# A change to a kernel

A Trainium2 kernel in raw Bass. Each change is traced through the code before it is run; then its result is given, and at the end why.

## The inputs

The reference program's inputs, by name, type and shape:

~~~text
x: float32 [8, 256, 512]
ctx_2048: float32 [8, 256, 512]
L0_xattn_ssm_kernel: float32 [32, 512]
L0_xattn_D: float32 [32]
L0_ffn_w1: float32 [2048, 512]
L0_ffn_b1: float32 [2048]
L0_ffn_w2: float32 [512, 2048]
L0_ffn_b2: float32 [512]
L1_xattn_context_lens: int32 [1]
L1_xattn_Wq: float32 [512, 512]
L1_xattn_bq: float32 [512]
L1_xattn_gq: float32 [512]
L1_xattn_Wk: float32 [512, 512]
L1_xattn_bk: float32 [512]
L1_xattn_gk: float32 [512]
L1_xattn_Wv: float32 [512, 512]
L1_xattn_bv: float32 [512]
L1_xattn_Wk_img: float32 [512, 512]
L1_xattn_bk_img: float32 [512]
L1_xattn_gk_img: float32 [512]
L1_xattn_Wv_img: float32 [512, 512]
L1_xattn_bv_img: float32 [512]
L1_xattn_Wo: float32 [512, 512]
L1_xattn_bo: float32 [512]
L1_ffn_wa: float32 [512, 16]
L1_ffn_rg: float32 [16, 512, 256]
L1_ffn_rgb: float32 [16, 256]
L1_ffn_rw1: float32 [16, 512, 256]
L1_ffn_rb1: float32 [16, 256]
L1_ffn_rw2: float32 [16, 256, 512]
L1_ffn_rb2: float32 [16, 512]
L1_ffn_sg: float32 [2, 512, 256]
L1_ffn_sgb: float32 [2, 256]
L1_ffn_sw1: float32 [2, 512, 256]
L1_ffn_sb1: float32 [2, 256]
L1_ffn_sw2: float32 [2, 256, 512]
L1_ffn_sb2: float32 [2, 512]
~~~

## The kernel

This version passes the check below. Parts that the changes do not touch are left out, as marked.

~~~python
from contextlib import ExitStack, contextmanager
import numpy as np
import concourse.bass as bass
from concourse import mybir
from concourse.alu_op_type import AluOpType as ALU
ACT = mybir.ActivationFunctionType
AX = mybir.AxisListType
F32 = mybir.dt.float32
BF16 = mybir.dt.bfloat16
I32 = mybir.dt.int32
U32 = mybir.dt.uint32
P = 128
B, S, D = 8, 256, 512
TOK = B * S
NT = TOK // P
DC = D // P
# ... lines 17 to 29 left out
        self.engine, self.sem, self.start, self.n, self.i, self.per = engine, sem, 0, 0, None, 0
# ... lines 31 to 49 left out
        self.nc, self.ins, self.out, self.scratch = nc, ins, out, scratch
        sb = lambda name, shape, dt: ctx.enter_context(nc.sbuf_tensor(name, shape, dt))
        self.x = sb("x_res", [P, NT, D], F32)
        self.ident = sb("ident", [P, P], F32)
# ... lines 54 to 58 left out
        self.vectors = sb("vectors", [P, 24], F32)
        self.w1T = self.w2T = None
        self.open_semaphores, self.semaphores = ExitStack(), []
    def semaphore(self, name):
        self.semaphores.append(self.open_semaphores.enter_context(self.nc.semaphore(name)))
        return self.semaphores[-1]
# ... lines 65 to 68 left out
            def _(pool):
                for s in used:
                    pool.sem_clear(s)
        self.open_semaphores.close()
def stage_constants(k):
    nc = k.nc
    with ExitStack() as ctx:
        taps = ctx.enter_context(nc.sbuf_tensor("taps", [H0, PAD + D], F32))
        forwards = ctx.enter_context(nc.sbuf_tensor("taps_forwards", [H0, D], F32))
        skip = ctx.enter_context(nc.sbuf_tensor("skip", [H0, 1], F32))
        sem = k.semaphore
        zeroed, selected = sem("c_zeroed"), sem("c_selected")
        taps_zeroed, taps_loaded, taps_ready, taps_stored = sem("c_tz"), sem("c_tl"), sem("c_tr"), sem("c_ts")
        block = ctx.enter_context(nc.Block())
# ... lines 83 to 96 left out
        def _(dve):
            dve.memset(taps[:, D:], 0.0).then_inc(taps_zeroed, 1)
            dve.wait_ge(taps_loaded, 32)
            dve.tensor_copy(taps[:, D - 2::-1], forwards[:, 1:]).then_inc(taps_ready, 1)
            dve.tensor_tensor(taps[:, D - 1:D], forwards[:, 0:1], skip[:, :], ALU.add).then_inc(taps_ready, 1)
        @block.sync
        def _(sp):
            sp.dma_start(forwards[:, :], k.ins["L0_xattn_ssm_kernel"]).then_inc(taps_loaded, 16)
            sp.dma_start(skip[:, :], k.ins["L0_xattn_D"].rearrange("(h o) -> h o", o=1)).then_inc(taps_loaded, 16)
            sp.wait_ge(taps_zeroed, 1)
            sp.wait_ge(taps_ready, 2)
            sp.dma_start(k.scratch["taps"], taps[:, :]).then_inc(taps_stored, 16)
            sp.wait_ge(taps_stored, 16)
def stage_ternary_weights(k):
    nc = k.nc
    W = FF * D // P
    HALF = 1024
    with ExitStack() as ctx:
        sb = lambda name, shape, dt: ctx.enter_context(nc.sbuf_tensor(name, shape, dt))
        raw = [sb(f"w_raw{i}", [P, W], F32) for i in range(2)]
# ... lines 117 to 121 left out
        sem = k.semaphore
        loaded = [sem("w_loaded0"), sem("w_loaded1")]
# ... lines 124 to 126 left out
        block = ctx.enter_context(nc.Block())
        GROUPS = W // HALF
# ... lines 129 to 138 left out
        def _(sp):
            sp.dma_start(raw[0][:, :].rearrange("p (a n) -> p a n", n=D),
                         k.ins["L0_ffn_w1"].rearrange("(a p) n -> p a n", p=P)).then_inc(loaded[0], 16)
            sp.dma_start(raw[1][:, :].rearrange("p (a n) -> p a n", n=FF),
                         k.ins["L0_ffn_w2"].rearrange("(a p) n -> p a n", p=P)).then_inc(loaded[1], 16)
# ... lines 144 to 193 left out
        sb = lambda name, shape, dt: ctx.enter_context(nc.sbuf_tensor(name, shape, dt))
        c_in = [sb(f"c_in{i}", [P, D], F32) for i in range(4)]
        xn = [sb(f"xn{i}", [P, D], F32) for i in range(4)]
        stats = sb("t_stats", [P, NT, 6], F32)
        mean = sb("t_mean", [P, NT], F32)
        var = sb("t_var", [P, NT], F32)
        diff = sb("t_diff", [P, NT], F32)
        rstd = sb("t_rstd", [P, NT], F32)
        ps = [ctx.enter_context(nc.psum_tensor(f"ps_tr{i}", [P, D], F32)) for i in range(4)]
        sem = k.semaphore
# ... lines 204 to 206 left out
        var_ready, rstd_ready, xn_ready, xn_used, dve_step = sem("t_var"), sem("t_rstd"), sem("t_xn"), sem("t_xnused"), sem("t_dve")
        block = ctx.enter_context(nc.Block())
# ... lines 209 to 211 left out
        def _(sp):
            for i in range(4):
                sp.dma_start(k.x[:, 4 * i:4 * i + 4, :], x_dram[:, 4 * i:4 * i + 4, :]).then_inc(x_loaded[i], 16)
            with sp.Fori(0, NT // 4) as i:
                for j in range(4):
                    sp.wait_ge(c_used, i * 4 + (j + 1))
                    sp.dma_start(c_in[j][:, :], c_dram[bass.ds(i * (4 * P) + j * P, P), :]).then_inc(c_loaded[j], 16)
# ... lines 219 to 239 left out
        def _(act):
            act.sem_inc(evacuated, 4)
            for n, dst in enumerate((ctxT, qT)):
                with act.Fori(0, NT // 4) as i:
                    for j in range(4):
                        act.wait_ge(transposed, i * 4 + (NT * n + j + 1))
                        act.activation(dst[:, :, bass.ds(i * (4 * P) + j * P, P)],
                                       ps[j][:, :].rearrange("p (c t) -> p c t", c=DC), ACT.Copy).then_inc(evacuated, 1)
# ... lines 248 to 271 left out
        def _(pool):
            pool.wait_ge(var_ready, 1)
            pool.tensor_tensor(rstd[:, :], var[:, :], k.pow_half[:, :], ALU.pow).then_inc(rstd_ready, 1)
# ... lines 275 to 278 left out
        sb = lambda name, shape, dt: ctx.enter_context(nc.sbuf_tensor(name, shape, dt))
# ... lines 280 to 283 left out
        sem = k.semaphore
        toep_loaded = [sem("a_toep0"), sem("a_toep1")]
        kv_ready, conv_done, y_read, prod_ready, reduced = (sem(f"a_{n}") for n in ("kv", "conv", "yread", "prod", "red"))
        block = ctx.enter_context(nc.Block())
# ... lines 288 to 292 left out
        def _(sp):
            with sp.Fori(0, H0 // 2) as i:
                for p in range(2):
                    sp.wait_ge(conv_done, i * 2 + (p + 1))
                    row = taps[bass.ds(i * 2 + p, 1), 0:D]
                    src = bass.AP(tensor=row.tensor, offset=row.offset, ap=[[1, P], [1, D]])
                    sp.dma_start(toep[p][:, :], src).then_inc(toep_loaded[p], 16)
        @block.gpsimd
        def _(pool):
            with pool.Fori(0, H0 // 2) as i:
                for p in range(2):
                    pool.wait_ge(conv_done, i * 2 + (p + 1))
                    for c in range(HD0):
                        n = HD0 - c
                        at = i * (2 * HD0) + (p * HD0 + c)
                        last = pool.tensor_tensor(kv[p][:, :, :, pair_at(c):pair_at(c) + n],
                                                  ctx4[:, :, :, bass.ds(at, 1)].broadcast_to([P, DC, B, n]),
                                                  ctx4[:, :, :, bass.ds(at, n)], ALU.mult)
                    last.then_inc(kv_ready, 1)
# ... lines 312 to 359 left out
        sb = lambda name, shape, dt: ctx.enter_context(nc.sbuf_tensor(name, shape, dt))
        part = [sb(f"e_part{i}", [P, DC, P], F32) for i in range(4)]
        stats = sb("e_stats", [P, NT, 6], F32)
        hi, lo, var, tmp, r1, r2 = (sb(f"e_{n}", [P, NT], F32) for n in ("hi", "lo", "var", "tmp", "r1", "r2"))
        ps = [ctx.enter_context(nc.psum_tensor(f"ps_e{i}", [P, D], F32)) for i in range(4)]
        sem = k.semaphore
        staged, transposed, added, seen, dve_step, var_ready, r_ready = (
            sem(f"e_{n}") for n in ("staged", "transposed", "added", "seen", "dve", "varr", "rr"))
        block = ctx.enter_context(nc.Block())
        @block.gpsimd
        def _(pool):
            with pool.Fori(0, NT // 4) as i:
                for j in range(4):
                    pool.wait_ge(transposed, i * 4 + (j + 1))
                    pool.tensor_copy(part[j][:, :, :], outT[:, :, bass.ds(i * (4 * P) + j * P, P)]).then_inc(staged, 1)
            for n, r in enumerate((r1, r2)):
                pool.wait_ge(var_ready, n + 1)
                pool.tensor_tensor(r[:, :], var[:, :], k.pow_half[:, :], ALU.pow).then_inc(r_ready, 1)
        @block.tensor
        def _(pe):
            pe.sem_inc(transposed, 4)
            with pe.Fori(0, NT // 4) as i:
                for j in range(4):
                    pe.wait_ge(staged, i * 4 + (j + 1))
                    pe.wait_ge(added, i * 4 + (j + 1))
                    for c in range(DC):
                        last = pe.matmul(ps[j][:, c * P:(c + 1) * P], part[j][:, c, :], k.reverse[:, :], start=True, stop=True)
                    last.then_inc(transposed, 1)
# ... lines 388 to 420 left out
def stage_ffn(k, mean, quant, dequant):
    nc = k.nc
    with ExitStack() as ctx:
        sb = lambda name, shape, dt: ctx.enter_context(nc.sbuf_tensor(name, shape, dt))
        b1 = sb("f_b1", [P, FF], F32)
        b2 = sb("f_b2", [P, D], F32)
# ... lines 427 to 434 left out
        NEG_MEAN, VAR, RSTD, AMAX, INV, QUANT, DEQUANT = range(7)
# ... lines 436 to 441 left out
        sem = lambda name: k.semaphore(("f_" + name))
        b_loaded, dve_step, aggregate_turn, zeros_set, zeroed = (sem(n) for n in ("bload", "dve", "aggr", "zs", "zd"))
# ... lines 444 to 449 left out
        block = ctx.enter_context(nc.Block())
        tile = lambda t: k.x[:, bass.ds(t, 1), :]
        one = lambda a, t: a[:, bass.ds(t, 1)]
        known = lambda n: isinstance(n, int)
        runs = lambda n, ahead: not known(n) or 0 <= n + ahead < NT
        @block.sync
        def _(sp):
            for dst, name, n in ((b1, "L0_ffn_b1", FF), (b2, "L0_ffn_b2", D)):
                src = k.ins[name]
                sp.dma_start(dst[:, :], bass.AP(tensor=src.tensor, offset=0, ap=[[0, P], [1, n]])).then_inc(b_loaded, 16)
            sp.wait_ge(zeros_set, 1)
            rows = k.scratch["rows"].rearrange("(j p) d -> j p d", p=2 * P)
            with sp.Fori(0, NBLK * BLK // (2 * P)) as i:
                sp.dma_start(rows[bass.ds(i, 1), :, :].rearrange("o (p s) d -> (o p) (s d)", s=2), zeros[:, :]).then_inc(zeroed, 16)
            sp.wait_ge(zeroed, 16 * (NBLK * BLK // (2 * P)))
# ... lines 465 to 572 left out
            def step(n, p):
                pool.wait_ge(stat_ready, n * 2 + 2)
                pool.tensor_tensor(col(p, RSTD), col(p, VAR), k.pow_half[:, 0:1], ALU.pow).then_inc(rstd_ready, 1)
                if runs(n, 2):
                    add_bias2(n + 2, p)
# ... lines 578 to 618 left out
            def step(n, p):
                if runs(n, 1):
                    up(n + 1, 1 - p)
                if runs(n, 2):
                    transpose_qa(n + 2, p)
                if runs(n, -1):
                    transpose_qb(n - 1, 1 - p)
                    down(n - 1, 1 - p)
# ... lines 627 to 637 left out
HEADS, HD = 16, 32
HC = P // HD
UNITS = HEADS // 2
VC = HD + 1
ROWS = {"bq": 0, "gq": 4, "bk": 8, "gk": 12, "sgb": 16, "sb1": 20}
SCORE_SCALE = float(HD) ** -0.5
def broadcast_rows(src, n):
    return bass.AP(tensor=src.tensor, offset=0, ap=[[0, P], [1, n]])
def known(n):
    return isinstance(n, int)
def three_products(pe, out, stationary, moving, first=True, last=True):
    for n, (a, b) in enumerate(((0, 0), (0, 1), (1, 0))):
        instruction = pe.matmul(out, stationary[a], moving[b], start=first and n == 0, stop=last and n == 2)
    return instruction
def stage_attention_weights(k, split, vectors, vbias, x_mean, x_rstd, sel):
    nc = k.nc
    names = ("L1_xattn_Wk_img", "L1_xattn_Wv_img", "L1_xattn_Wq", "L1_xattn_Wo")
    with ExitStack() as ctx:
        sb = lambda name, shape, dt: ctx.enter_context(nc.sbuf_tensor(name, shape, dt))
        raw = [sb(f"aw_raw{i}", [P, DC, D], F32) for i in range(2)]
# ... lines 658 to 661 left out
        sem = lambda name: k.semaphore(("w2_" + name))
        loaded = [sem("load0"), sem("load1")]
        high_ready, low_ready, rows_zeroed, rows_loaded, rows_turned, dve_step, b_loaded = (
            sem(n) for n in ("high", "low", "rz", "rl", "rt", "dve", "bl"))
        stat_done, var_ready, sel_set = (sem(n) for n in ("stat", "var", "sel"))
        block = ctx.enter_context(nc.Block())
# ... lines 668 to 696 left out
        def _(act):
            for n in range(4):
                act.wait_ge(loaded[n % 2], 16 * (n // 2 + 1))
                act.activation(split[n][:, 0, :, :], raw[n % 2][:, :, :], ACT.Copy).then_inc(high_ready, 1)
        @block.tensor
        def _(pe):
            pe.wait_ge(rows_loaded, 16 * 8)
            pe.transpose(ps[:, :], rows[:, :], k.ident[:, :]).then_inc(rows_turned, 1)
        @block.vector
        def _(dve):
# ... lines 707 to 711 left out
            dve.sem_inc(var_ready, 1)
            for n in range(4):
                dve.wait_ge(high_ready, n + 1)
                dve.tensor_tensor(split[n][:, 1, :, :], raw[n % 2][:, :, :], split[n][:, 0, :, :], ALU.subtract).then_inc(low_ready, 1)
            dve.wait_ge(rows_turned, 1)
            dve.tensor_copy(vectors[:, :], ps[:, 0:vectors.shape[1]])
def square_sums(pe, k, out, sq):
    for t in range(TPB):
        for c in range(DC):
            last = pe.matmul(out[:, t:t + 1], sq[:, c, t * P:(t + 1) * P], k.ones[:, 0:1], start=(c == 0), stop=(c == DC - 1))
    return last
def spread_on_diagonals(dve, k, diag, r):
# ... lines 724 to 729 stand in the diff
    with ExitStack() as ctx:
# ... lines 731 to 737 stand in the diff
        kn = sb("kv_kn", [P, DC, S], F32)
        k_hi = [sb(f"kv_khi{i}", [P, DC, S], BF16) for i in range(2)]
        k_lo = [sb(f"kv_klo{i}", [P, DC, S], BF16) for i in range(2)]
        vf = [sb(f"kv_vf{i}", [P, D], F32) for i in range(2)]
        psK = [ctx.enter_context(nc.psum_tensor(f"ps_k{i}", [P, 2, S], F32)) for i in range(2)]
        psV = [ctx.enter_context(nc.psum_tensor(f"ps_v{i}", [P, D], F32)) for i in range(2)]
        psR = ctx.enter_context(nc.psum_tensor("ps_r", [P, 2, S], F32))
        sem = lambda name: k.semaphore(("k_" + name))
        c_high, c_low, k_psum, v_psum, squared, sum_psum, var_ready, r_ready, diag_ready, r_psum = (
            sem(n) for n in ("ch", "cl", "kp", "vp", "sq", "sp", "vr", "rr", "di", "rp"))
        normed, k_high, k_low, v_full, v_high = (sem(n) for n in ("norm", "kh", "kl", "vf", "vh"))
        stacked = [sem("st0"), sem("st1")]
        block = ctx.enter_context(nc.Block())
        at = lambda b: bass.ds(b * S, S)
# ... lines 752 to 766 stand in the diff
            pool.memset(v_lo[:, :, :, HD:], 0.0)
            def step(b, p):
                pool.wait_ge(var_ready, b + 1)
                pool.tensor_tensor(r[:, :], v[:, :], k.pow_half[:, 0:TPB], ALU.pow).then_inc(r_ready, 1)
            batches(pool, step)
        @block.sync
        def _(sp):
            def step(b, p):
                sp.wait_ge(k_low, b + 1)
# ... lines 776 to 795 stand in the diff
                    act.activation(vtile(v_hi, b, t), heads(vf[t][:, :]), ACT.Copy).then_inc(v_high, 1)
# ... lines 797 to 815 stand in the diff
                        dve.wait_ge(v_high, b * 2 + (t - 1))
                    dve.tensor_tensor(vf[t][:, :], psV[t][:, :], vbias[:, :], ALU.add).then_inc(v_full, 1)
                for t in range(2):
                    dve.wait_ge(v_high, b * 2 + (t + 1))
                    dve.tensor_tensor(vtile(v_lo, b, t), heads(vf[t][:, :]), vtile(v_hi, b, t), ALU.subtract)
                if not known(b) or b + 2 < B:
                    split_context(b + 2, p)
                dve.wait_ge(sum_psum, b + 1)
# ... lines 824 to 845 stand in the diff
                        last = three_products(pe, psK[f // 2][:, f % 2, :],
# ... lines 847 to 865 stand in the diff
        sb = lambda name, shape, dt: ctx.enter_context(nc.sbuf_tensor(name, shape, dt))
        two = lambda name, shape, dt: [sb(f"{name}{i}", shape, dt) for i in range(2)]
        bo = sb("at_bo", [P, D], F32)
        xn = two("at_xn", [P, D], F32)
        x_hi, x_lo = sb("at_xhi", [P, DC, S], BF16), sb("at_xlo", [P, DC, S], BF16)
        qn, sq = sb("at_qn", [P, DC, S], F32), sb("at_sq", [P, DC, S], F32)
        v, r = (sb(f"at_{n}", [P, TPB], F32) for n in ("v", "r"))
        diag = sb("at_diag", [P, TPB, P], F32)
        q_hi, q_lo = sb("at_qhi", [P, DC, S], BF16), sb("at_qlo", [P, DC, S], BF16)
# ... lines 875 to 889 left out
        sem = lambda name: k.semaphore(("at_" + name))
        b_loaded, dve_step, maxes_zeroed = (sem(n) for n in ("bl", "dve", "mz"))
        s_psum, max_read, maxes_ready, m_psum, maxT_ready, st_psum, exped, p_high, p_low, o_psum, o_read = (
            sem(n) for n in ("sp", "mr", "mx", "mp", "mt", "stp", "ex", "ph", "pl", "op", "od"))
        xn_ready, biased, xt_psum, x_high, x_low, q_psum, squared, normed, q_high, q_low = (
            sem(n) for n in ("xn", "bi", "xtp", "xh", "xl", "qp", "sq", "no", "qh", "ql"))
        sum_psum, var_ready, r_ready, diag_ready, r_psum = (sem(n) for n in ("sup", "var", "rr", "di", "rp"))
        ot_psum, ot_high, ot_low, y_psum, y_added = (sem(n) for n in ("otp", "oth", "otl", "yp", "ya"))
        stacked = [sem("st0"), sem("st1")]
        k_loaded = [sem("kl0"), sem("kl1")]
        block = ctx.enter_context(nc.Block())
# ... lines 901 to 904 left out
        G = UNITS
        def stack_count(b, p):
            return b * (STACK_INCS // 2) + (2 - p) * (STACK_INCS // 2)
        def steps(engine, step, link=None, per=0):
# ... lines 909 to 919 left out
        def _(sp):
            sp.dma_start(bo[:, :], broadcast_rows(k.ins["L1_xattn_bo"], D)).then_inc(b_loaded, 16)
            def step(b, p, u):
                if u == 2 and in_q(b, 1):
                    if not known(b) or b >= 1:
                        sp.wait_ge(st_psum, b * G)
# ... lines 926 to 933 stand in the diff
                        for h in range(HC):
                            sp.dma_start(qs[1 - p][j * HD:(j + 1) * HD, h, :, :], part[h * HD:(h + 1) * HD, :, :])\
                              .then_inc(stacked[1 - p], 16)
            steps(sp, step)
        @block.gpsimd
        def _(pool):
            pool.memset(maxes[:, :, :], 0.0).then_inc(maxes_zeroed, 1)
            pool.wait_ge(b_loaded, 16)
            def step(b, p, u):
                if u == 5 and in_q(b, 2):
                    for t in range(2):
                        pool.wait_ge(xn_ready, b * 2 + (4 + t + 1))
# ... lines 946 to 957 left out
        def _(act):
            def biased_and_squared(q, c):
                act.wait_ge(q_psum, q * DC + (c + 1))
                if c == 0 and (not known(q) or q):
                    act.wait_ge(normed, q * DC)
                bias = vectors[:, ROWS["bq"] + c:ROWS["bq"] + c + 1]
                act.activation(qn[:, c, :], psP[1 - c % 2][:, 0:S], ACT.Identity, bias=bias).then_inc(squared, 1)
                act.activation(sq[:, c, :], psP[1 - c % 2][:, 0:S], ACT.Square, bias=bias).then_inc(squared, 1)
            def step(b, p, u):
# ... lines 967 to 969 left out
                if u == 2 and in_q(b, 1):
                    act.wait_ge(normed, b * DC + 2 * DC)
                    if not known(b) or b + 1 >= 1:
                        act.wait_ge(stacked[p], stack_count(b, p))
                    act.activation(q_hi[:, :, :], qn[:, :, :], ACT.Copy).then_inc(q_high, 1)
# ... lines 975 to 997 left out
        def _(dve):
            link = Link(dve, dve_step)
            dve.wait_ge(maxes_zeroed, 1)
            def step(b, p, u):
# ... lines 1002 to 1032 left out
                if in_g(b, u, -2):
# ... lines 1034 to 1037 left out
                    dst = o[po][:, :, uo * 2 * HD:(uo + 1) * 2 * HD].rearrange("p q (j d) -> p j q d", j=2)
# ... lines 1039 to 1064 left out
        def _(pe):
# ... lines 1066 to 1084 left out
            def values(b, u, g):
# ... lines 1086 to 1118 left out
            def step(b, p, u):
# ... lines 1120 to 1130 left out
                if u == 0 and in_q(b, 1):
                    pe.wait_ge(squared, b * (2 * DC) + 4 * DC)
                    square_sums(pe, k, psP[0], sq).then_inc(sum_psum, 1)
# ... lines 1134 to 1137 left out
                if u == 2 and in_q(b, -1):
                    pe.wait_ge(o_read, b * G)
                    if in_q(b, 1):
                        pe.wait_ge(normed, b * DC + 2 * DC)
# ... lines 1142 to 1152 left out
                if u == 5 and in_q(b, 2):
                    for t in range(2):
                        pe.wait_ge(xn_ready, b * 2 + (4 + t + 1))
# ... lines 1156 to 1167 left out
E_N = 16
SH_N = 2
FE = 256
F2 = FE // P
BLK = 256
# ... lines 1173 to 1179 stand in the diff
        two = lambda name, shape, dt: [sb(f"{name}{i}", shape, dt) for i in range(2)]
        wa = sb("r_wa", [P, DC, E_N], F32)
        stats = sb("r_stats", [P, NT, 6], F32)
        mean, var, tmp, rstd = (sb(f"r_{n}", [P, NT], F32) for n in ("mean", "var", "tmp", "rstd"))
        xn, xT = two("r_xn", [P, D], F32), two("r_xT", [P, DC, P], F32)
# ... lines 1185 to 1190 stand in the diff
        block = ctx.enter_context(nc.Block())
        row = lambda a, t: a[:, bass.ds(t, 1), :]
        cols = lambda a, t: a[:, :, bass.ds(t * P, P)]
        chunks = lambda a: a.rearrange("p (c t) -> p c t", c=DC)
# ... lines 1195 to 1200 stand in the diff
            pool.tensor_tensor(rstd[:, :], var[:, :], k.pow_half[:, :], ALU.pow).then_inc(rstd_ready, 1)
# ... lines 1202 to 1208 stand in the diff
            link = Link(dve, dve_step)
            for t in range(NT):
                dve.bn_stats(stats[:, t, :], k.x[:, t, :]).then_inc(stat_done, 1)
            dve.wait_ge(stat_done, NT)
# ... lines 1213 to 1307 stand in the diff
        sb = lambda name, shape, dt: ctx.enter_context(nc.sbuf_tensor(name, shape, dt))
        two = lambda name, shape, dt: [sb(f"{name}{i}", shape, dt) for i in range(2)]
        best = sb("s_best", [P, NT, 8], F32)
        index = sb("s_index", [P, NT, 8], U32)
        indexf = sb("s_indexf", [P, NT, 8], F32)
        iota_e = sb("s_iota_e", [P, E_N], F32)
# ... lines 1314 to 1317 left out
        before = sb("s_before", [P, P], F32)
# ... lines 1319 to 1328 left out
        psR = ctx.enter_context(nc.psum_tensor("ps_sr", [P, 2, NT * E_N], F32))
# ... lines 1330 to 1332 left out
        sem = lambda name: k.semaphore(("s_" + name))
# ... lines 1334 to 1336 left out
        block = ctx.enter_context(nc.Block())
        CH = TOK // BLK
        @block.gpsimd
        def _(pool):
            pool.iota(iota_e[:, :], [[1, E_N]], base=0, channel_multiplier=0, allow_small_or_imprecise_dtypes=True).then_inc(consts, 1)
# ... lines 1342 to 1468 left out
def stage_experts(k, wrow):
    nc = k.nc
    with ExitStack() as ctx:
        sb = lambda name, shape, dt: ctx.enter_context(nc.sbuf_tensor(name, shape, dt))
        two = lambda name, shape, dt: [sb(f"{name}{i}", shape, dt) for i in range(2)]
        raw = [two(f"e_raw{m}", [P, DC * FE], F32) for m in range(3)]
        wb = [two(f"e_wb{m}", [P, F2], F32) for m in range(2)]
        hi, lo = ([two(f"e_{n}{m}", [P, DC * FE], BF16) for m in range(3)] for n in ("hi", "lo"))
# ... lines 1477 to 1481 left out
        psX = [ctx.enter_context(nc.psum_tensor(f"ps_ex{i}", [P, D], F32)) for i in range(ST)]
# ... lines 1483 to 1485 left out
        sem = lambda name: k.semaphore(("e_" + name))
        up_loaded, down_loaded, biases_loaded, rows_loaded, stored = (
            [sem(f"{n}{i}") for i in range(2)] for n in ("ul", "dl", "bl", "rl", "st"))
        up_high, up_low, down_high, down_low, x_psum, x_high, x_low, gu_psum, gelu_done, y_full, y_high, y_low = (
            sem(n) for n in ("uh", "ulo", "dh", "dlo", "xp", "xh", "xl", "gu", "ge", "yf", "yh", "yl"))
        d_psum, out_ready, row_ready, gather_turn = (sem(n) for n in ("dp", "or", "rr", "turn"))
        wrow_p = two("e_wrow", [P, 1], U32)
        block = ctx.enter_context(nc.Block())
# ... lines 1494 to 1508 left out
        exists = lambda j: not known(j) or 0 <= j < NBLK
        first = lambda j: known(j) and j < 2
# ... lines 1511 to 1535 left out
            def step(n, p):
                if exists(n + 2):
                    gathers(n + 2, p)
# ... lines 1539 to 1550 left out
            def step(n, p):
                if exists(n + 2):
                    load(n + 2, p)
                if exists(n - 2):
                    store(n - 2, p)
# ... lines 1556 to 1656 left out
        def _(pe):
            def turn(j, p):
                pe.wait_ge(rows_loaded[p], half(j, p, 16) + 16)
                if not known(j) or j:
                    pe.wait_ge(x_low, j * ST)
                for s in range(ST):
                    for c in range(DC):
                        last = pe.transpose(psX[s][:, c * P:(c + 1) * P], rows[p][:, s, c::DC], k.ident[:, :])
                    last.then_inc(x_psum, 1)
# ... lines 1666 to 1687 left out
            def step(n, p):
                if exists(n + 1):
                    turn(n + 1, 1 - p)
                if exists(n):
                    up(n, p)
                if exists(n - 1):
                    down(n - 1, 1 - p)
            steps(pe, step)
def stage_combine(k, slots, share, combine, out):
# ... lines 1697 to 1705 stand in the diff
        sem = lambda name: k.semaphore(("m_" + name))
        b_loaded, b_high, b_low, turned, mix_high, mix_low, b_psum, b_added, first_added, done = (
            sem(n) for n in ("bl", "bh", "blo", "tu", "mh", "ml", "bp", "ba", "fa", "do"))
        gathered = [sem(f"g{i}") for i in range(4)]
        stored = sem("st")
        block = ctx.enter_context(nc.Block())
        out_dram = out.rearrange("b s d -> (b s) d")
        @block.gpsimd
        def _(pool):
            for t in range(NT):
                if t >= 4:
                    pool.wait_ge(done, t - 3)
                for s in range(2):
                    pool.indirect_dma_start(out=got[t % 4][:, s, :], out_offset=None, in_=k.scratch["results"],
                                            in_offset=bass.IndirectOffsetOnAxis(ap=slots[:, s, t:t + 1], axis=0))\
# ... lines 1721 to 1738 stand in the diff
                for j in range(4):
                    last = pe.transpose(psC[i][:, j, :], combine[:, 4 * i + j, :], k.ident[:, :])
                last.then_inc(turned, 1)
            pe.wait_ge(b_low, 1)
            for t in range(NT):
                pe.wait_ge(mix_low, t // 4 + 1)
                if t >= 2:
                    pe.wait_ge(b_added, t - 1)
                three_products(pe, psB[t % 2][:, :], [a[:, t, :] for a in (mixT_hi, mixT_lo)], [b2_hi[:, :], b2_lo[:, :]])\
# ... lines 1748 to 1758 stand in the diff
                dve.wait_ge(b_psum, t + 1)
                dve.tensor_tensor(x, x, psB[t % 2][:, :], ALU.add).then_inc(b_added, 1)
                dve.wait_ge(gathered[t % 4], 32 * (t // 4 + 1))
                dve.wait_ge(b_added, t + 1)
# ... lines 1763 to 1765 left out
def build(nc, ins, out, scratch):
    with ExitStack() as ctx:
        k = Kernel(nc, ins, out, scratch, ctx)
        left = lambda stack, name, shape, dt: stack.enter_context(nc.sbuf_tensor(name, shape, dt))
        stage_constants(k)
        with ExitStack() as attention:
            with ExitStack() as context:
                ctxT = context.enter_context(nc.sbuf_tensor("ctxT", [P, DC, TOK], F32, side="right"))
                with ExitStack() as low:
# ... lines 1775 to 1777 left out
                    mean, quant, dequant = (left(low, n, [P, NT], F32) for n in ("ffn_mean", "ffn_quant", "ffn_dequant"))
# ... lines 1779 to 1793 left out
                with ExitStack() as kv:
                    kw, vw = (left(kv, n, [P, 2, DC, D], BF16) for n in ("kw", "vw"))
# ... lines 1796 to 1798 left out
            stage_attention(k, ks, v_hi, v_lo, qw, ow, k.vectors, x_mean, x_rstd, sel)
        slots = left(ctx, "slots", [P, 2, NT], U32)
        share = left(ctx, "share", [P, 2, NT], F32)
        combine = left(ctx, "combine", [P, NT, E_N], F32)
        wrow = left(ctx, "wrow", [P, NBLK], U32)
        with ExitStack() as moe:
            xf = left(moe, "xf", [P, NT, D], F32)
            xT_hi, xT_lo = (left(moe, n, [P, DC, TOK], BF16) for n in ("xT_hi", "xT_lo"))
# ... lines 1807 to 1815 stand in the diff
        k.open_semaphores.close()
def program(nc, ins, out):
    scratch = {"taps": nc.dram_tensor("taps_padded", [H0, PAD + D], F32, kind="Internal").ap(),
               "keys": nc.dram_tensor("keys_stacked", [B, P, HC, DC, S], BF16, kind="Internal").ap(),
               "rows": nc.dram_tensor("expert_rows", [NBLK * BLK, D], F32, kind="Internal").ap(),
               "results": nc.dram_tensor("expert_results", [NBLK * BLK, D], F32, kind="Internal").ap()}
    build(nc, ins, out, scratch)
# ... lines 1823 to 1827 left out
def kernel(**inputs):
# ... lines 1829 to 1831 left out
    arrays, ins = {}, {}
    for name in INPUTS:
        a = np.ascontiguousarray(inputs[name])
        arrays[f"in_{name}"] = a
        ins[name] = nc.dram_tensor(f"in_{name}", a.shape, mybir.dt.from_np(a.dtype), kind="ExternalInput").ap()
# ... lines 1837 to 1839 left out
~~~

## The check

Each version is built for the chip and then run in the instruction-level simulator with its race detector on. The run must end, and the outputs must be finite and agree with the reference within bounds. A version can fail by a data race, a semaphore race, a deadlock, NaN or inf, wrong values, a read of memory that it has not written, or a refusal by the build. The simulator fills memory that was never written with NaN and refuses most reads of bytes that still belong to an earlier tile.

## Change 1, to the kernel above

~~~diff
--- before.py
+++ after.py
@@ -724,6 +724,7 @@
     for t in range(TPB):
         last = dve.tensor_scalar(diag[:, t, :], k.ident[:, :], r[:, t:t + 1], None, ALU.mult)
     return last
+KEY_INCS = 16 * 4
 STACK_INCS = 16 * HC * 4
 def stage_keys_values(k, ctxT, kw, vw, vectors, vbias, ks, v_hi, v_lo):
     nc = k.nc
@@ -731,7 +732,7 @@
         sb = lambda name, shape, dt: ctx.enter_context(nc.sbuf_tensor(name, shape, dt))
         c_hi = [sb(f"kv_chi{i}", [P, DC, S], BF16) for i in range(2)]
         c_lo = [sb(f"kv_clo{i}", [P, DC, S], BF16) for i in range(2)]
-        u = sb("kv_u", [P, DC, S], F32)
+        u = [sb(f"kv_u{i}", [P, DC, S], F32) for i in range(2)]
         sq = sb("kv_sq", [P, DC, S], F32)
         v, r = (sb(f"kv_{n}", [P, TPB], F32) for n in ("v", "r"))
         diag = sb("kv_diag", [P, TPB, P], F32)
@@ -752,15 +753,17 @@
         heads = lambda a: a.rearrange("p (o h d) -> p o h d", o=1, d=HD)
         vtile = lambda a, b, t: a[:, bass.ds(b * 2 + t, 1), :, 0:HD]
         def stack_count(b, p):
-            return b * (4 * 16 // 2) - p * (4 * 16 // 2)
-        def batches(engine, step):
+            return b * (KEY_INCS // 2) + (2 - p) * (KEY_INCS // 2)
+        def batches(engine, step, last=B - 1):
             for b in range(2):
-                step(b, b)
+                step(b, b % 2)
             with engine.Fori(0, (B - 4) // 2) as i:
                 for p in range(2):
                     step(i * 2 + (p + 2), p)
-            for b in range(B - 2, B):
+            for b in range(B - 2, last + 1):
                 step(b, b % 2)
+        first = lambda b: known(b) and b == 0
+        exists = lambda b: not known(b) or 0 <= b < B
         @block.gpsimd
         def _(pool):
             pool.memset(v_hi[:, :, :, HD:], 1.0)
@@ -776,20 +779,29 @@
                 for j, part in enumerate((k_hi[p], k_lo[p]) * 2):
                     rows = ks[bass.ds(b, 1), j * HD:(j + 1) * HD, :, :, :].rearrange("o d h c s -> (o h) d (c s)")
                     sp.dma_start(rows, part[:, :, :].rearrange("p c s -> p (c s)")).then_inc(stacked[p], 16)
+            for p in range(2):
+                sp.sem_inc(stacked[p], KEY_INCS)
             batches(sp, step)
             for p in range(2):
-                sp.wait_ge(stacked[p], B // 2 * 4 * 16)
+                sp.wait_ge(stacked[p], (B // 2 + 1) * KEY_INCS)
         @block.scalar
         def _(act):
             def split_context(b, p):
                 act.activation(c_hi[p][:, :, :], ctxT[:, :, at(b)], ACT.Copy).then_inc(c_high, 1)
             def step(b, p):
+                if exists(b):
+                    products(b, p)
+                if exists(b - 1):
+                    high(b - 1, 1 - p)
+            def products(b, p):
                 act.wait_ge(k_psum, b + 1)
-                if not known(b) or b:
-                    act.wait_ge(normed, b * DC)
+                if not known(b) or b >= 2:
+                    act.wait_ge(normed, b * DC - DC)
+                if not first(b):
+                    act.wait_ge(sum_psum, b)
                 for c in range(DC):
                     bias = vectors[:, ROWS["bk"] + c:ROWS["bk"] + c + 1]
-                    act.activation(u[:, c, :], psK[c // 2][:, c % 2, :], ACT.Identity, bias=bias).then_inc(squared, 1)
+                    act.activation(u[p][:, c, :], psK[c // 2][:, c % 2, :], ACT.Identity, bias=bias).then_inc(squared, 1)
                     act.activation(sq[:, c, :], psK[c // 2][:, c % 2, :], ACT.Square, bias=bias).then_inc(squared, 1)
                 for t in range(2):
                     act.wait_ge(v_full, b * 2 + (t + 1))
@@ -797,19 +809,24 @@
                 if not known(b) or b + 2 < B:
                     act.wait_ge(v_psum, b * 2 + 2)
                     split_context(b + 2, p)
+            def high(b, p):
                 act.wait_ge(normed, b * DC + DC)
-                if not known(b) or b >= 2:
-                    act.wait_ge(stacked[p], stack_count(b, p))
+                act.wait_ge(stacked[p], stack_count(b, p))
                 act.activation(k_hi[p][:, :, :], kn[:, :, :], ACT.Copy).then_inc(k_high, 1)
             split_context(0, 0)
             split_context(1, 1)
-            batches(act, step)
+            batches(act, step, B)
         @block.vector
         def _(dve):
             def split_context(b, p):
                 dve.wait_ge(c_high, b + 1)
                 dve.tensor_tensor(c_lo[p][:, :, :], ctxT[:, :, at(b)], c_hi[p][:, :, :], ALU.subtract).then_inc(c_low, 1)
             def step(b, p):
+                if exists(b - 1):
+                    normalise(b - 1, 1 - p)
+                if exists(b):
+                    products(b, p)
+            def products(b, p):
                 for t in range(2):
                     dve.wait_ge(v_psum, b * 2 + (t + 1))
                     if not known(b) or b:
@@ -824,22 +841,23 @@
                 dve.tensor_scalar(v[:, :], psR[:, 0, 0:TPB], 1.0 / D, RMS_EPS, ALU.mult, ALU.add).then_inc(var_ready, 1)
                 dve.wait_ge(r_ready, b + 1)
                 spread_on_diagonals(dve, k, diag, r).then_inc(diag_ready, 1)
+            def normalise(b, p):
                 if not known(b) or b:
                     dve.wait_ge(k_high, b)
                 dve.wait_ge(r_psum, b + 1)
                 for c in range(DC):
-                    dve.scalar_tensor_tensor(kn[:, c, :], u[:, c, :], vectors[:, ROWS["gk"] + c:ROWS["gk"] + c + 1],
+                    dve.scalar_tensor_tensor(kn[:, c, :], u[p][:, c, :], vectors[:, ROWS["gk"] + c:ROWS["gk"] + c + 1],
                                              psR[:, 1, :], ALU.mult, ALU.mult).then_inc(normed, 1)
                 dve.wait_ge(k_high, b + 1)
                 dve.tensor_tensor(k_lo[p][:, :, :], kn[:, :, :], k_hi[p][:, :, :], ALU.subtract).then_inc(k_low, 1)
             split_context(0, 0)
             split_context(1, 1)
-            batches(dve, step)
+            batches(dve, step, B)
         @block.tensor
         def _(pe):
-            def step(b, p):
+            def keys(b, p):
                 pe.wait_ge(c_low, b + 1)
-                if not known(b) or b:
+                if not first(b):
                     pe.wait_ge(squared, b * (2 * DC))
                 for f in range(DC):
                     for c in range(DC):
@@ -847,19 +865,32 @@
                                               [kw[:, s, c, f * P:(f + 1) * P] for s in range(2)],
                                               [c_hi[p][:, c, :], c_lo[p][:, c, :]], c == 0, c == DC - 1)
                 last.then_inc(k_psum, 1)
-                for t in range(2):
-                    if not known(b) or b:
-                        pe.wait_ge(v_full, b * 2 + (t - 1))
-                    for c in range(DC):
-                        last = three_products(pe, psV[t][:, :], [a[p][:, c, t * P:(t + 1) * P] for a in (c_hi, c_lo)],
-                                              [vw[:, s, c, :] for s in range(2)], c == 0, c == DC - 1)
-                    last.then_inc(v_psum, 1)
-                pe.wait_ge(squared, b * (2 * DC) + 2 * DC)
-                square_sums(pe, k, psR[:, 0, :], sq).then_inc(sum_psum, 1)
+            def spread(b):
                 pe.wait_ge(diag_ready, b + 1)
                 pe.matmul(psR[:, 1, :], k.ones[:, :], diag[:, :, :].rearrange("p t q -> p (t q)"), start=True, stop=True)\
                   .then_inc(r_psum, 1)
-            batches(pe, step)
+            def values(b, p, t):
+                if not first(b):
+                    pe.wait_ge(v_full, b * 2 + (t - 1))
+                for c in range(DC):
+                    last = three_products(pe, psV[t][:, :], [a[p][:, c, t * P:(t + 1) * P] for a in (c_hi, c_lo)],
+                                          [vw[:, s, c, :] for s in range(2)], c == 0, c == DC - 1)
+                last.then_inc(v_psum, 1)
+            def sums(b):
+                pe.wait_ge(squared, b * (2 * DC) + 2 * DC)
+                if not first(b):
+                    pe.wait_ge(normed, b * DC)
+                square_sums(pe, k, psR[:, 0, :], sq).then_inc(sum_psum, 1)
+            def step(b, p):
+                if exists(b):
+                    keys(b, p)
+                if exists(b - 1):
+                    spread(b - 1)
+                if exists(b):
+                    values(b, p, 0)
+                    values(b, p, 1)
+                    sums(b)
+            batches(pe, step, B)
 def stage_attention(k, ks, v_hi, v_lo, qw, ow, vectors, x_mean, x_rstd, sel):
     nc = k.nc
     with ExitStack() as ctx:
@@ -926,8 +957,6 @@
                     sp.dma_start(kb[1 - p][:, :, :, :], ks[bass.ds(b + 1, 1), :, :, :, :].rearrange("o p h c s -> (o p) h c s"))\
                       .then_inc(k_loaded[1 - p], 16)
                 if u == 3 and in_q(b, 1):
-                    if not known(b) or b >= 1:
-                        sp.wait_ge(st_psum, b * G)
                     for j, part in enumerate((q_hi, q_hi, q_lo, q_lo)):
                         if j % 2 == 0:
                             sp.wait_ge((q_high, q_low)[j // 2], b + 2)
@@ -1173,7 +1202,7 @@
 ST = BLK // P
 NBLK = (2 * TOK + E_N * (BLK - 1)) // BLK
 FLOOR = 0.498
-def stage_router(k, xf, xT_hi, xT_lo, xaff):
+def stage_router(k, xf, xT_hi, xT_lo, xaff, sgu, sd):
     nc = k.nc
     with ExitStack() as ctx:
         sb = lambda name, shape, dt: ctx.enter_context(nc.sbuf_tensor(name, shape, dt))
@@ -1185,6 +1214,10 @@
         ex = sb("r_exp", [P, NT, E_N], F32)
         psX = [ctx.enter_context(nc.psum_tensor(f"ps_rx{i}", [P, D], F32)) for i in range(2)]
         psL = ctx.enter_context(nc.psum_tensor("ps_rl", [P, NT * E_N], F32))
+        raw = [sb(f"r_raw{i}", [P, 1024], F32) for i in range(6)]
+        w_loaded, w_high = [k.semaphore(f"r_w{i}") for i in range(6)], k.semaphore("r_whi")
+        dst = [(sgu, e, m) for e in range(SH_N) for m in range(2)] + [(sd, e, 0) for e in range(SH_N)]
+        place = lambda n, s: (dst[n][0][:, s, dst[n][1], dst[n][2], :] if n < 4 else dst[n][0][:, s, dst[n][1], :])
         sem = lambda name: k.semaphore(("r_" + name))
         wa_loaded, stat_done, dve_step, var_ready, rstd_ready, xn_ready, added, x_psum, xT_ready, x_high, x_low, logits, exped = (
             sem(n) for n in ("wa", "stat", "dve", "var", "rstd", "xn", "add", "xp", "xT", "xh", "xl", "log", "ex"))
@@ -1195,6 +1228,10 @@
         @block.sync
         def _(sp):
             sp.dma_start(wa[:, :, :], k.ins["L1_ffn_wa"].rearrange("(c p) e -> p c e", p=P)).then_inc(wa_loaded, 16)
+            for n in range(6):
+                src = k.ins[("L1_ffn_sg", "L1_ffn_sw1")[dst[n][2]] if n < 4 else "L1_ffn_sw2"][dst[n][1], :, :]
+                sp.dma_start(raw[n][:, :].rearrange("p (c n) -> p c n", c=D // P if n < 4 else F2),
+                             src.rearrange("(c p) n -> p c n", p=P)).then_inc(w_loaded[n], 16)
         @block.gpsimd
         def _(pool):
             pool.wait_ge(var_ready, 1)
@@ -1202,7 +1239,7 @@
             with pool.Fori(0, NT // 2) as i:
                 for p in range(2):
                     t = i * 2 + p
-                    pool.wait_ge(xn_ready, i * 2 + (p + 1))
+                    pool.wait_ge(xn_ready, i * 4 + (2 * p + 2))
                     pool.tensor_tensor(row(k.x, t), row(k.x, t), xn[p][:, :].unsqueeze(1), ALU.add).then_inc(added, 1)
         @block.vector
         def _(dve):
@@ -1213,95 +1250,72 @@
             mean_var(link, dve, stats, mean[:, :], var[:, :], tmp[:, :], LN_EPS)
             dve.sem_inc(var_ready, 1)
             dve.wait_ge(rstd_ready, 1)
-            dve.sem_inc(added, 2)
+            def normalise(t, p):
+                if not known(t) or t >= 2:
+                    dve.wait_ge(added, t - 1)
+                    dve.wait_ge(x_psum, t - 1)
+                scale = (mean[:, bass.ds(t, 1)], rstd[:, bass.ds(t, 1)], ALU.subtract, ALU.mult)
+                dve.tensor_scalar(xn[p][:, :], row(k.x, t), *scale).then_inc(xn_ready, 1)
+                dve.tensor_scalar(row(xf, t), row(k.x, t), *scale).then_inc(xn_ready, 1)
             def split(t, p):
                 dve.wait_ge(x_high, t + 1)
                 dve.tensor_tensor(cols(xT_lo, t), xT[p][:, :, :], cols(xT_hi, t), ALU.subtract).then_inc(x_low, 1)
-            with dve.Fori(0, NT // 2) as i:
+            normalise(0, 0)
+            normalise(1, 1)
+            with dve.Fori(0, NT // 2 - 1) as i:
                 for p in range(2):
-                    t = i * 2 + p
-                    dve.wait_ge(added, i * 2 + (p + 1))
-                    dve.wait_ge(x_psum, i * 2 + (p + 1))
-                    dve.tensor_scalar(xn[p][:, :], row(k.x, t), mean[:, bass.ds(t, 1)], rstd[:, bass.ds(t, 1)],
-                                      ALU.subtract, ALU.mult)
-                    dve.tensor_scalar(row(xf, t), row(k.x, t), mean[:, bass.ds(t, 1)], rstd[:, bass.ds(t, 1)],
-                                      ALU.subtract, ALU.mult).then_inc(xn_ready, 1)
-                    split(t, p)
+                    normalise(i * 2 + (p + 2), p)
+                    split(i * 2 + p, p)
+            for t in range(NT - 2, NT):
+                split(t, t % 2)
             dve.wait_ge(exped, 1)
             link(dve.tensor_scalar(ex[:, :, :], ex[:, :, :], 1.0, None, ALU.add))
             dve.reciprocal(xaff[:, :, :], ex[:, :, :])
+            for n in range(6):
+                dve.wait_ge(w_high, n + 1)
+                dve.tensor_tensor(place(n, 1), raw[n][:, :], place(n, 0), ALU.subtract)
         @block.tensor
         def _(pe):
-            pe.sem_inc(x_psum, 2)
+            def turn(t, p):
+                pe.wait_ge(xn_ready, t * 2 + 1)
+                if not known(t) or t >= 2:
+                    pe.wait_ge(xT_ready, t - 1)
+                for c in range(DC):
+                    last = pe.transpose(psX[p][:, c * P:(c + 1) * P], xn[p][:, c * P:(c + 1) * P], k.ident[:, :])
+                last.then_inc(x_psum, 1)
+            def score(t, p):
+                pe.wait_ge(xT_ready, t + 1)
+                for c in range(DC):
+                    last = pe.matmul(psL[:, bass.ds(t * E_N, E_N)], xT[p][:, c, :], wa[:, c, :],
+                                     start=(c == 0), stop=(c == DC - 1))
+                last.then_inc(logits, 1)
             pe.wait_ge(wa_loaded, 16)
-            with pe.Fori(0, NT // 2) as i:
+            turn(0, 0)
+            turn(1, 1)
+            with pe.Fori(0, NT // 2 - 1) as i:
                 for p in range(2):
-                    t = i * 2 + p
-                    pe.wait_ge(xn_ready, i * 2 + (p + 1))
-                    pe.wait_ge(xT_ready, i * 2 + (p + 1))
-                    for c in range(DC):
-                        last = pe.transpose(psX[p][:, c * P:(c + 1) * P], xn[p][:, c * P:(c + 1) * P], k.ident[:, :])
-                    last.then_inc(x_psum, 1)
-                    pe.wait_ge(xT_ready, i * 2 + (p + 3))
-                    for c in range(DC):
-                        last = pe.matmul(psL[:, bass.ds(t * E_N, E_N)], xT[p][:, c, :], wa[:, c, :],
-                                         start=(c == 0), stop=(c == DC - 1))
-                    last.then_inc(logits, 1)
+                    score(i * 2 + p, p)
+                    turn(i * 2 + (p + 2), p)
+            for t in range(NT - 2, NT):
+                score(t, t % 2)
         @block.scalar
         def _(act):
-            act.sem_inc(xT_ready, 2)
             act.sem_inc(logits, 2)
             act.sem_inc(x_low, 2)
             with act.Fori(0, NT // 2) as i:
                 for p in range(2):
                     t = i * 2 + p
-                    act.wait_ge(x_psum, i * 2 + (p + 3))
+                    act.wait_ge(x_psum, t + 1)
                     act.wait_ge(logits, i * 2 + (p + 1))
                     act.wait_ge(x_low, i * 2 + (p + 1))
                     act.activation(xT[p][:, :, :], chunks(psX[p][:, :]), ACT.Copy).then_inc(xT_ready, 1)
-                    act.wait_ge(xT_ready, i * 2 + (p + 3))
+                    act.wait_ge(xT_ready, t + 1)
                     act.activation(cols(xT_hi, t), xT[p][:, :, :], ACT.Copy).then_inc(x_high, 1)
             act.wait_ge(logits, NT + 2)
             act.activation(ex[:, :, :].rearrange("p t e -> p (t e)"), psL[:, :], ACT.Exp, scale=-1.0).then_inc(exped, 1)
-def stage_shared_weights(k, sgu, sd, sbias):
-    nc = k.nc
-    with ExitStack() as ctx:
-        sb = lambda name, shape, dt: ctx.enter_context(nc.sbuf_tensor(name, shape, dt))
-        raw = [sb(f"sw_raw{i}", [P, 1024], F32) for i in range(6)]
-        sem = lambda name: k.semaphore(("sw_" + name))
-        loaded, b_loaded, high = [sem(f"l{i}") for i in range(6)], sem("bl"), sem("hi")
-        block = ctx.enter_context(nc.Block())
-        dst = [(sgu, e, m) for e in range(SH_N) for m in range(2)] + [(sd, e, 0) for e in range(SH_N)]
-        place = lambda n, s: (dst[n][0][:, s, dst[n][1], dst[n][2], :] if n < 4 else dst[n][0][:, s, dst[n][1], :])
-        @block.sync
-        def _(sp):
             for n in range(6):
-                e = dst[n][1]
-                src = k.ins[("L1_ffn_sg", "L1_ffn_sw1")[dst[n][2]] if n < 4 else "L1_ffn_sw2"][e, :, :]
-                c = D // P if n < 4 else F2
-                sp.dma_start(raw[n][:, :].rearrange("p (c n) -> p c n", c=c),
-                             src.rearrange("(c p) n -> p c n", p=P)).then_inc(loaded[n], 16)
-            for e in range(SH_N):
-                src = k.ins["L1_ffn_sb2"]
-                sp.dma_start(sbias[:, e, :], bass.AP(tensor=src.tensor, offset=e * D, ap=[[0, P], [1, D]])).then_inc(b_loaded, 16)
-        @block.scalar
-        def _(act):
-            for n in range(6):
-                act.wait_ge(loaded[n], 16)
-                act.activation(place(n, 0), raw[n][:, :], ACT.Copy).then_inc(high, 1)
-        @block.vector
-        def _(dve):
-            for n in range(6):
-                dve.wait_ge(high, n + 1)
-                dve.tensor_tensor(place(n, 1), raw[n][:, :], place(n, 0), ALU.subtract)
-        @block.gpsimd
-        def _(pool):
-            added = sem("ad")
-            pool.wait_ge(b_loaded, 32)
-            pool.tensor_tensor(sbias[:, 0, :], sbias[:, 0, :], sbias[:, 1, :], ALU.add).then_inc(added, 1)
-            pool.wait_ge(added, 1)
-            with pool.Fori(0, NT) as t:
-                pool.tensor_tensor(k.x[:, bass.ds(t, 1), :], k.x[:, bass.ds(t, 1), :], sbias[:, 0:1, :], ALU.add)
+                act.wait_ge(w_loaded[n], 16)
+                act.activation(place(n, 0), raw[n][:, :], ACT.Copy).then_inc(w_high, 1)
 def stage_route_and_shared(k, xf, xT_hi, xT_lo, xaff, sgu, sd, slots, share, combine, wrow):
     nc = k.nc
     with ExitStack() as ctx:
@@ -1697,9 +1711,11 @@
     nc = k.nc
     with ExitStack() as ctx:
         sb = lambda name, shape, dt: ctx.enter_context(nc.sbuf_tensor(name, shape, dt))
-        b2 = sb("m_b2", [E_N, D], F32)
-        b2_hi, b2_lo = sb("m_b2hi", [E_N, D], BF16), sb("m_b2lo", [E_N, D], BF16)
-        mixT_hi, mixT_lo = (sb(f"m_mix{n}", [E_N, NT, P], BF16) for n in ("h", "l"))
+        ALL_N = E_N + SH_N
+        b2 = sb("m_b2", [ALL_N, D], F32)
+        b2_hi, b2_lo = sb("m_b2hi", [ALL_N, D], BF16), sb("m_b2lo", [ALL_N, D], BF16)
+        mixT_hi, mixT_lo = (sb(f"m_mix{n}", [ALL_N, NT, P], BF16) for n in ("h", "l"))
+        mix_set = k.semaphore("m_ms")
         got = [sb(f"m_got{i}", [P, 2, D], F32) for i in range(4)]
         psC = [ctx.enter_context(nc.psum_tensor(f"ps_mc{i}", [E_N, 4, P], F32)) for i in range(4)]
         psB = [ctx.enter_context(nc.psum_tensor(f"ps_mb{i}", [P, D], F32)) for i in range(2)]
@@ -1721,18 +1737,20 @@
                         .then_inc(gathered[t % 4], 16)
         @block.sync
         def _(sp):
-            sp.dma_start(b2[:, :], k.ins["L1_ffn_rb2"]).then_inc(b_loaded, 16)
+            sp.dma_start(b2[0:E_N, :], k.ins["L1_ffn_rb2"]).then_inc(b_loaded, 16)
+            sp.dma_start(b2[E_N:, :], k.ins["L1_ffn_sb2"]).then_inc(b_loaded, 16)
             for t in range(NT):
                 sp.wait_ge(done, t + 1)
                 sp.dma_start(out_dram[t * P:(t + 1) * P, :], k.x[:, t, :]).then_inc(stored, 16)
             sp.wait_ge(stored, 16 * NT)
         @block.scalar
         def _(act):
-            act.wait_ge(b_loaded, 16)
+            act.wait_ge(b_loaded, 32)
+            act.wait_ge(mix_set, 2)
             act.activation(b2_hi[:, :], b2[:, :], ACT.Copy).then_inc(b_high, 1)
             for i in range(4):
                 act.wait_ge(turned, i + 1)
-                act.activation(mixT_hi[:, 4 * i:4 * i + 4, :], psC[i][:, :, :], ACT.Copy).then_inc(mix_high, 1)
+                act.activation(mixT_hi[0:E_N, 4 * i:4 * i + 4, :], psC[i][:, :, :], ACT.Copy).then_inc(mix_high, 1)
         @block.tensor
         def _(pe):
             for i in range(4):
@@ -1748,11 +1766,13 @@
                     .then_inc(b_psum, 1)
         @block.vector
         def _(dve):
+            dve.memset(mixT_hi[:, :, :], 1.0).then_inc(mix_set, 1)
+            dve.memset(mixT_lo[:, :, :], 0.0).then_inc(mix_set, 1)
             dve.wait_ge(b_high, 1)
             dve.tensor_tensor(b2_lo[:, :], b2[:, :], b2_hi[:, :], ALU.subtract).then_inc(b_low, 1)
             for i in range(4):
                 dve.wait_ge(mix_high, i + 1)
-                dve.tensor_tensor(mixT_lo[:, 4 * i:4 * i + 4, :], psC[i][:, :, :], mixT_hi[:, 4 * i:4 * i + 4, :],
+                dve.tensor_tensor(mixT_lo[0:E_N, 4 * i:4 * i + 4, :], psC[i][:, :, :], mixT_hi[0:E_N, 4 * i:4 * i + 4, :],
                                   ALU.subtract).then_inc(mix_low, 1)
             for t in range(NT):
                 x = k.x[:, t, :]
@@ -1807,9 +1827,7 @@
             xaff = left(moe, "xaff", [P, NT, E_N], F32)
             sgu = left(moe, "sgu", [P, 2, SH_N, 2, DC * FE], BF16)
             sd = left(moe, "sd", [P, 2, SH_N, F2 * D], BF16)
-            sbias = left(moe, "sbias", [P, SH_N, D], F32)
-            stage_router(k, xf, xT_hi, xT_lo, xaff)
-            stage_shared_weights(k, sgu, sd, sbias)
+            stage_router(k, xf, xT_hi, xT_lo, xaff, sgu, sd)
             stage_route_and_shared(k, xf, xT_hi, xT_lo, xaff, sgu, sd, slots, share, combine, wrow)
         stage_experts(k, wrow)
         stage_combine(k, slots, share, combine, out)
~~~

### Trace

1. The diff, in order.
- `KEY_INCS = 64` is new. `stage_keys_values` makes `u` a pair and gives `stack_count` an extra 64.
- `batches` takes `last`, and `first` and `exists` are added.
- SP pre-pays `stacked[p]` by 64 and ends on 320.
- ACT is split into `products` and `high`, and DVE into `normalise` and `products`. PE is split into `keys`, `spread`, `values` and `sums`. All three run one step longer.
- `stage_attention` loses an SP wait on `st_psum` before the stacking DMAs.
- The router takes in the shared weight load and split (`raw`, `w_loaded`, `w_high`). Its DVE and PE loops are peeled, and `xn_ready` now counts two per tile.
- `stage_shared_weights` and `sbias` go.
- Combine grows to 18 rows, with `mix_set` memsets and a second DMA into `b2`.

2. Loop bounds. `batches(..., B)` runs steps 0 and 1, then the Fori for 2 to 5 ((8-4)//2 = 2 trips of 2), then 6, 7 and 8. Step 8 has p = 0, `exists(8)` is false and `exists(7)` is true, so only the trailing half runs, with buffer 1 - p = 1. Batch 7 belongs in buffer 1. Inside the Fori, p = 0 gives b - 1 = 2i + 1, which is odd and also uses buffer 1. The indices agree.

3. Does `stack_count` match the pre-payment? For b = 0, p = 0 it gives 64, and for b = 1, p = 1 it gives 32 + 32 = 64; both are met by `sp.sem_inc(stacked[p], KEY_INCS)`. For b = 2 it gives 128, which is 64 plus the four DMAs of batch 0. For b = 7, p = 1 it gives 224 + 32 = 256, or 64 + 3·64. The final wait is (4 + 1)·64 = 320, or 64 + 4·64. Each wait takes the full sum of the DMAs it needs, as the DMA page of the Trainium skill requires. These counts close.

4. Is `u[p]` reused too early? ACT `products(b)` waits `normed >= 4b - 4`. `normalise(b - 2)` brings `normed` to 4(b - 1), the same number. `sq` is guarded by `act.wait_ge(sum_psum, b)`, after the sums of b - 1 have read it. Both are safe.

5. `psR` is [128, 2, 256] F32, which is 2 KiB, one bank. PE `sums(b)` could collide with DVE reading row 1 in `normalise(b - 1)`. The new `pe.wait_ge(normed, b * DC)` asks for 4b, all of that batch's reads. PE `spread(b)` waits `diag_ready`, which DVE raises after reading row 0. The bank is kept apart.

6. Progress across engines, since the halves are ordered differently on ACT and DVE. The step functions are:
- ACT: `products(b, p)` and then `high(b - 1, 1 - p)`.
- DVE: `normalise(b - 1, 1 - p)` and then `products(b, p)`.
- PE: `keys(b)`, `spread(b - 1)`, `values(b)`, `sums(b)`.

Step 0, ACT: `k_psum >= 1` is met by `keys(0)`, `squared` goes to 8, and ACT then waits `v_full` 1 and 2. DVE skips `normalise(-1)`, takes `v_psum` 1 and 2, and raises `v_full` to 2. ACT raises `v_high` to 2, and after `v_psum >= 2` does `split_context(2)`. DVE writes the `v_lo` tiles, does its own `split_context(2)`, takes `sum_psum >= 1`, raises `var_ready`, gets `r_ready` from Pool and raises `diag_ready` to 1. Batch 0 of the products finishes.

7. Step 1, PE. `keys(1)` needs `c_low >= 2` and `squared >= 8`, both present, and `k_psum` goes to 2. `spread(0)` needs `diag_ready >= 1`, so `r_psum` goes to 1. `values(1, ·, 0)` needs `v_full >= 1` and `values(1, ·, 1)` needs `v_full >= 2`; both hold, so `v_psum` reaches 4. `sums(1)` needs `squared >= 16` and `normed >= 4`.

Step 1, DVE. `normalise(0, 0)` skips the first wait, passes `r_psum >= 1`, writes the four chunks of `kn` and raises `normed` to 4. It then stands at `dve.wait_ge(k_high, b + 1)`, which asks for `k_high >= 1`.

Step 1, ACT. `products(1, 1)` passes `k_psum >= 2` and `sum_psum >= 1`, writes `u[1]` and `sq`, and raises `squared` to 16. It then stands at `act.wait_ge(v_full, b * 2 + (t + 1))`, which for b = 1, t = 0 asks for `v_full >= 3`.

8. Can either wait be met? `k_high` is raised only by the ACT instruction in `high`. `high(0, 0)` stands after `products(1, 1)` in ACT's stream, so it has not been issued. `v_full` is raised only by `dve.tensor_tensor(vf[t]...).then_inc(v_full, 1)` in DVE `products`. Its third increment is in `products(1, 1)`, behind the `k_high` wait on DVE. `v_full` stands at 2 and `k_high` at 0.

Is there a pre-payment? This stage's only new `sem_inc` is on `stacked`. The diff and the kernel together print every line of the ACT and DVE bodies, and no other increment of these two names appears. The overview page of the Trainium skill gives each engine its own instruction stream and program counter, so neither engine can jump past its wait. The old ACT step had the `k_high` activation inside the same batch, ahead of the next batch's `v_full` wait, so it had no such cycle.

9. What the others do. PE passes `sums(1)` and reaches `keys(2)`: `c_low >= 3` holds from DVE step 0 and `squared >= 16` holds. `spread(1)` then needs `diag_ready >= 2`, which never comes. Pool waits for `var_ready >= 2`, and SP waits for `k_low >= 1`. Nobody outside the pair can release it.

10. Remaining places, briefly. In attention, the removed `st_psum` wait guarded reuse of `qs[1 - p]`. ACT's `u == 2` step in the printed code waits `stacked` and `normed` only, and the PE lines that raise `normed`'s predecessors are partly left out, so nothing is concluded there.

In the router, DVE `normalise(t)` waits `added >= t - 1` and `x_psum >= t - 1`. For t = 2 that is 1 and 1, the finish of tile 0. Pool's `xn_ready >= 2t + 2` comes after both DVE reads of `k.x`. PE's 2t + 1 is the first of the two, which is `xn` itself. ACT's `logits` pre-pay of 2 at tile t gives `logits >= t + 1`, so tile t - 2 has been scored before `xT[p]` is overwritten.

In combine, rows 16 and 17 of `mixT_hi` are 1.0 and of `mixT_lo` 0.0, so both shared biases are added. ACT waits `mix_set >= 2` before writing rows 0 to 15. `b2[E_N:]` is a DMA destination, and both DMAs are covered by the wait for 32.

11. The build. The second `u` adds 4 KiB per partition. No operand in this stage changes memory or engine. A refusal ahead of the run is not indicated.

12. Weighing. The ACT and DVE cycle at step 1 of `stage_keys_values` holds on every schedule, because both waits sit ahead of each other's only source. The possible race over `qs` in attention would come later and is uncertain. The stage before it is unchanged. The forecast is a hang: ACT on `v_full >= 3`, DVE on `k_high >= 1`.

Verdict before the run: it deadlocks (chance of passing: 3 in 100).

### Result

The version deadlocked.

~~~text
DeadlockException: Deadlock detected!
simulate(): machine quiescent with 14 timeline(s) still parked — deadlock:
  Core 0: DVE waits for ACT, ACT waits for DVE.
  The program has branches, so an instruction said to be still to come may never run.
  Core 0: DVE is stuck at I-2838 (TensorTensor, kernel.py:852): k_kh (Sem192) is 0 and must be >= 1. ACT I-2642 (Activation, kernel.py:815) would add 1, but comes 4 instructions after I-2635, where ACT is stuck; 5 more instructions would add to it.
  Core 0: ACT is stuck at I-2635 (Activation, kernel.py:808): k_vf (Sem194) is 2 and must be >= 3. DVE I-2841 (TensorTensor, kernel.py:834) would add 1, but comes 2 instructions after I-2838, where DVE is stuck; 9 more instructions would add to it.
  Core 0: PE is stuck at I-3277 (Matmult, kernel.py:870): k_di (Sem189) is 1 and must be >= 2. DVE I-2855 (TensorScalarPtr, kernel.py:725) wo
~~~

## Trying a fix

Trace step 8 found this cycle: DVE I-2838 needs k_kh 1 and has 0; ACT I-2635 needs k_vf 3 and has 2. DVE must issue `products(b)` before its `k_high` wait; moving only the `k_lo` subtraction behind it keeps the overlap. PE's k_di wait follows; the message is cut there.

~~~diff
--- before.py
+++ after.py
@@ -827,4 +827,6 @@
                 if exists(b):
                     products(b, p)
+                if exists(b - 1):
+                    low(b - 1, 1 - p)
             def products(b, p):
                 for t in range(2):
@@ -849,4 +851,5 @@
                     dve.scalar_tensor_tensor(kn[:, c, :], u[p][:, c, :], vectors[:, ROWS["gk"] + c:ROWS["gk"] + c + 1],
                                              psR[:, 1, :], ALU.mult, ALU.mult).then_inc(normed, 1)
+            def low(b, p):
                 dve.wait_ge(k_high, b + 1)
                 dve.tensor_tensor(k_lo[p][:, :, :], kn[:, :, :], k_hi[p][:, :, :], ALU.subtract).then_inc(k_low, 1)
~~~

DVE now raises `v_full` before it waits for `k_high`, so ACT leaves `products(b)` and reaches `high(b - 1)`. `kn` stays intact until `low` has read it, and the stacked wait before `k_hi` still covers `k_lo` reuse. Counts are unchanged. The removed attention wait looks redundant, since SP makes the same `st_psum` wait at `u == 2`. The remaining risk is a hidden fault in the router, combine or left-out lines. Chance of passing: 88 in 100.

The patched version failed with a data race.

~~~text
RaceCondition: Single-core race (core 0)
WRITE(kv_kn) without proper synchronization with prior op READ(kv_kn) which is DVE instruction #1026, but this WRITE is only synchronized with DVE instructions through #1025.
Prior Instruction I-2855 : DVE TensorTensor wait:S[k_kh]>=1 out=[dt.bfloat16@kv_klo0_set:[[1024, 128], [1, 1024]]] in=[dt.float32@kv_kn_set:[[1024, 128], [1, 1024]], dt.bfloat16@kv_khi0_set:[[1024, 128], [1, 1024]]] op=AluOpType.subtract  update:S[k_kl]++1
[cut]
~~~

### A second try, on top of the first

The run shows that the deadlock is gone and that the first patch fell short. The message names a WRITE of `kv_kn` against READ I-2855, DVE instruction #1026, while the write is synchronized only through #1025. I-2855 is the subtraction in `low`. The first patch placed it at the end of the step, directly ahead of the next `normalise`. That `normalise` waits for `k_high` and `r_psum`, neither of which follows from the subtraction, and then overwrites `kn`. Before the move, the waits in `products` stood between the read and the next write. The subtraction already raises `k_low`, which reaches b once the reads for batches 0 to b - 1 are complete. A repair can wait for that count before `normalise(b)` writes `kn`. The message ends at `[cut]`, and no further race is printed.

~~~diff
--- before.py
+++ after.py
@@ -847,4 +847,5 @@
                 if not known(b) or b:
                     dve.wait_ge(k_high, b)
+                    dve.wait_ge(k_low, b)
                 dve.wait_ge(r_psum, b + 1)
                 for c in range(DC):
~~~

`normalise(b)` now waits until `low(b - 1)` has finished reading `kn`. Its increment is the b-th of `k_low` and stands earlier in the DVE stream, so the new wait adds no cycle. Later increments come after the wait, so the count is not racy. The `v`, `r`, `diag`, `vf` and `k_lo` reuses are ordered by their existing waits. A fault in a later stage could still have been hidden, because the run ended in this one. Chance of passing: 88 in 100.

The patched version passed the check.

The run confirms that the order of the halves ends the cycle and that `k_low` orders the reuse of `kn`; the patched version was not run on a chip. The first try's "`kn` stays intact until `low` has read it" was not ensured, as the race showed. Both faults are cured. The overlap stays, but `k_lo` and its DMAs now follow DVE's next `products`. The first try's "must" is too strong: putting `high` ahead of ACT's `products` would also break this cycle (not run).

## Why change 1 failed

The rule comes from the code's program order on each engine, together with the Trainium skill's architecture overview: each engine has its own instruction stream, and they synchronise only through semaphores. Before the change, each batch's `high` and `k_lo` work came ahead of the next batch's products on both engines, so no wait in the next batch's products stood in front of a release for the previous one. The same waits would hang a chip (not run).

The second fault has its own rule: in this check, program order on DVE does not count as completion of its earlier compute instructions. On DVE, a write over an operand needs a wait that follows from the completion of its last read, or an explicit drain between the two. The old step had one, since DVE waited for `r_ready` after raising `var_ready` behind that read. The new `k_low` wait supplies it again.

The trace in hindsight. Steps 6 to 9 decided it, and they hold. Step 10 left the removed `st_psum` wait open because of left-out lines. The printed code settles it: SP makes the same wait at `u == 2`, ahead of the stacking DMAs at `u == 3`, and the patched version keeps the removal and passes. The router, combine, `stacked` and `psR` checks are likewise consistent with that pass, as is step 11's view that the build accepts the version. The race over `kn` came from the first try's reordering and was not in the version that was traced.

To carry over. When a loop is software-pipelined by splitting each engine's batch into halves, write the new order of the halves for every engine and check, at the first overlapping step, that no two engines each wait ahead of the instruction that the other is waiting for. One engine may wait for the next batch's data ahead of its release for the previous batch, as ACT still does in the patched version, when its partner supplies that data without waiting for the release. After moving a half, check again which wait now orders the last read of each buffer before its next write, on the same engine too.
